# A change to a kernel

A Trainium2 kernel in raw Bass. Each change is traced through the code before it is run; then its result is given, and at the end why.

## The inputs

From the reference program:

~~~python
kernel_name = 'mk_conv_seq_d2_conv_nchw256_7ca1c2'
~~~

The reference program's inputs, by name, type and shape:

~~~text
x: float32 [4, 256, 64, 64]
L0_conv_w1: float32 [16, 256]
L0_conv_b1: float32 [16]
L1_conv_weights: float32 [256, 256, 3, 3]
L1_conv_gamma: float32 [256]
L1_conv_beta: float32 [256]
~~~

## The kernel

This version passes the check below. Parts that the changes do not touch are left out, as marked.

~~~python
from contextlib import ExitStack
import numpy as np
import concourse.bass as bass
from concourse import mybir
F32 = mybir.dt.float32
F32R = mybir.dt.float32r
BF16 = mybir.dt.bfloat16
I16 = mybir.dt.int16
ALU = mybir.AluOpType
ACT = mybir.ActivationFunctionType
AX = mybir.AxisListType
ds = bass.ds
NB, C, H, W = 4, 256, 64, 64
N = H * W
CT = C // 128
KF = 16
KE = 3 * KF
KS = KE + 2
S0 = 64
MT = N // 128
QC = 512
QT = QC // 128
CH = N // QC
NT = NB * CH
GM = 2
G = MT // GM
NG = NT * G
GW = GM * QC
SU = 2 * G
LAG = 24
RP = 3
SL = N // 512
FW = 512
FU = N // (2 * FW)
XP = 6
XB = 3
XG = MT // 4
DEN = 10.0
EPS = 1e-5
TAPS = 9
PW = W + 2
UR = 16
UN = H // UR
UP = UR // 2
VK = 4
VLEN = VK * CT * UP * PW
PADLEN = CT * (UR + 2) * PW
YX = VLEN - 3 * UR * W
def v_view(t):
    return t[:, 0:VLEN].rearrange("p (k c r w) -> p k c r w", k=VK, c=CT, w=PW)
def pad_view(t):
    return t[:, 0:PADLEN // 2].bitcast(BF16).rearrange("p (c r w) -> p c r w", c=CT, w=PW)
def load_x2(sp, x2d, b, to, sems):
    view = x2d.rearrange("(b t p n) -> b t p n", t=CT, p=128, n=N)
    per = UR * W
    for k in range(UN):
        for c in range(CT):
            sp.dma_start(to[:, c, k * per:(k + 1) * per], view[b, c, :, k * per:(k + 1) * per]
                         ).then_inc(sems[k], 16)
def sign_unit(nc, act, b, u, r, r_in, due, pads, signed, tiles=range(CT)):
    lo, hi = max(u * UR - 1, 0), min((u + 1) * UR + 1, H)
    for k in range(lo // UR, (hi - 1) // UR + 1):
        act.wait_ge(r_in[k], due)
    row = lo - (u * UR - 1)
    for c in tiles:
        nc.scalar.activation(pads[u % 2][:, c, row:row + hi - lo, 1:1 + W],
                             r[:, c, lo * W:hi * W].rearrange("p (h w) -> p h w", w=W),
                             ACT.Sign).then_inc(signed, 1)
def transform_unit(nc, pad, v, v_done):
    d = [pad[:, :, k:k + 2 * UP - 1:2, :] for k in range(4)]
    nc.gpsimd.tensor_tensor(v[:, 0], d[0], d[2], ALU.subtract)
    nc.gpsimd.tensor_tensor(v[:, 1], d[1], d[2], ALU.add)
    nc.gpsimd.tensor_tensor(v[:, 2], d[2], d[1], ALU.subtract)
    nc.gpsimd.tensor_tensor(v[:, 3], d[1], d[3], ALU.subtract).then_inc(v_done, 1)
def attention(nc, x, xt, w1r, cols, wn, wt, rd, x2d, T0, shared):
    xn, An, Bn, fw, tab, wk, al, sems = shared
    w_in, w_signed, wk_done, al_done, r0_in, pad_zero, signed, v_done, x2_stored = sems
    pads = [pad_view(fw), pad_view(tab)]
    V = [v_view(An), v_view(Bn)]
    sw = [xn[:, c, TAPS * C:TAPS * C * 3 // 2].bitcast(BF16).rearrange("p (t o) -> p t o", o=C) for c in range(CT)]
    with ExitStack() as ctx:
        def sb(name, shape, dt):
            return ctx.enter_context(nc.sbuf_tensor(name, shape, dt))
        def ps(name, shape, dt=F32):
            return ctx.enter_context(nc.psum_tensor(name, shape, dt))
        def sem(name):
            return ctx.enter_context(nc.semaphore(name))
        T = [T0, sb("T1", [128, N], F32R)]
        U = [sb(f"U{k}", [128, QC], F32R) for k in range(2)]
        xh = sb("xh", [128, MT, C], F32R)
        xl = sb("xl", [128, MT, C], F32R)
        P = sb("P", [128, 2, GW], F32)
        Ph = sb("Ph", [128, RP, GW], F32R)
        Pl = sb("Pl", [128, RP, GW], F32R)
        xres = sb("xres", [128, 2, CT, QC], F32)
        tc = sb("tc", [128, CT, QC], F32)
        R = sb("R", [128, QC], F32)
        tb = sb("tb", [128, CT, QC], F32)
        sr = sb("sr", [128, 32], F32)
        sh = sb("sh", [128, QT], F32R)
        rows_t = sb("rows_t", [128, 32], F32)
        nb = sb("nb", [128, 2, SU], F32)
        bsum = sb("bsum", [128, 2, SU], F32)
        dd = sb("dd", [128, SU], F32)
        wg = sb("wg", [128, SU], F32)
        wd = sb("wd", [128, SU], F32)
        negm = sb("negm", [128, QT], F32)
        den = sb("den", [128, QT], F32)
        col = sb("col", [128, 2], F32)
        Fp = [xn[:, 1, k * FW:(k + 1) * FW] for k in range(2)]
        f1 = [xn[:, 1, (2 + k) * FW:(3 + k) * FW] for k in range(2)]
        hl = [xn[:, 1, (4 + k) * FW:(5 + k) * FW] for k in range(2)]
        w1s = xn[:, 1, 6 * FW:6 * FW + CT * 64].rearrange("p (c k) -> p c k", c=CT)
        xp = [t[:, k * 2048:(k + 1) * 2048].bitcast(F32).rearrange("p (c n) -> p c n", c=CT)
              for t in (An, Bn) for k in range(2)]
        xp += [t[:, 0:1024].rearrange("p (c n) -> p c n", c=CT) for t in (fw, tab)]
        landed = [wk[:, :, :, :, :].rearrange("p c k x o -> p (c k x o)")[
            :, m * 8 * C:(m + 1) * 8 * C].bitcast(F32).rearrange("p (k c) -> p k c", k=4) for m in range(XB)]
        acc_t = [ps(f"acct_{c}", [128, QC]) for c in range(CT)]
        accb = ps("accb", [128, CT * QC])
        acc_b = [accb[:, c * QC:(c + 1) * QC] for c in range(CT)]
        ee = ps("ee", [128, GW])
        scw = ps("scw", [128, GW])
        sc = [scw[:, k * 512:(k + 1) * 512] for k in range(2)]
        wide = [scw, ee, accb]
        w1_in = sem("w1_in")
        col_in = sem("col_in")
        fill_done = sem("fill_done")
        xp_in = [sem(f"xp_in{k}") for k in range(XP)]
        f_filled = sem("f_filled")
        fp_done = sem("fp_done")
        f1_done = sem("f1_done")
        hl_done = sem("hl_done")
        ts_in = [sem(f"ts_in{k}") for k in range(2)]
        te_in = [sem(f"te_in{k}") for k in range(2)]
        us_in = [sem(f"us_in{k}") for k in range(2)]
        ue_in = [sem(f"ue_in{k}") for k in range(2)]
        row_in = sem("row_in")
        s_done = sem("s_done")
        nmax_done = sem("nmax_done")
        bsum_done = sem("bsum_done")
        negm_done = sem("negm_done")
        dd_done = sem("dd_done")
        wg_done = sem("wg_done")
        wd_done = sem("wd_done")
        den_done = sem("den_done")
        shift_h = sem("shift_h")
# ... lines 148 to 155 left out
        e_done = sem("e_done")
        p_done = sem("p_done")
        ph_done = sem("ph_done")
        pl_done = sem("pl_done")
# ... lines 160 to 166 left out
        outer_done = sem("outer_done")
        inner_done = sem("inner_done")
        PA = G * (NT - 1)
        UH = LAG - 2
        def unit_count(v):
            return v + 1 - UH if v >= 2 * UH else v // 2 + 1
        def unit_at(v):
            t, w = divmod(v, SU)
            pair, half = divmod(w, 2)
            j, i = divmod(pair, QT)
            return t, 2 * j + half, i
        HEAD_F = {0: (0, 1, 2), 4: (3,)}
        HEAD_HL = {0: (0, 1), 2: (2,), 4: (3,)}
        steps = [divmod(n, G) for n in range(-LAG, NG)]
        xb = x.rearrange("(b t p n) -> b p t n", t=CT, p=128, n=N)
        def projected(t, g):
            b, q = divmod(t, CH)
            if t >= 0 and b < NB - 1 and 1 <= q <= FU and g == 5:
                return (b + 1) * FU + q - 1
            return None
        def part_groups(t):
            if t == NT - 1:
                return (1, 2, 3, 4, 5, 6)
            if t % CH == 0:
                return (2, 5, 8, 11, 12, 13)
            if t % CH == CH - 1:
                return (1, 2, 3, 6, 9, 12)
            return (1, 3, 5, 7, 12, 13)
        def split_at(t, g):
            b, q = divmod(t, CH)
            if t < 0 or q not in (0, CH - 1):
                return None
            n = g + (G if q == 0 else 0) - 3
            nxt = b if q == 0 else b + 1
            if n % 3 == 2 or not 0 <= n // 3 < XG or not 0 < nxt < NB:
                return None
            return 2 * (nxt * XG + n // 3) + n % 3
        block = ctx.enter_context(nc.Block())
        @block.sync
        def _(sp):
            def load_piece(s):
                if s >= XP:
                    sp.wait_ge(f_filled, 2 * ((s - XP) // 2 + 1))
                b, sl = divmod(s, SL)
                sp.dma_start(xp[s % XP], xb[b, :, :, sl * 512:(sl + 1) * 512]).then_inc(xp_in[s % XP], 16)
            def load_xt(m):
                if m >= XB:
                    sp.wait_ge(xl_done, 2 * (m - XB + 1))
                at = m * (4 * 128 * C)
                sp.dma_start(landed[m % XB].rearrange("p k c -> p (k c)"),
                             xt[at:at + 4 * 128 * C].rearrange("(p n) -> p n", p=128)).then_inc(xt_in[m % XB], 16)
            def load_res(t):
                b, q = divmod(t, CH)
                if t >= 2:
                    sp.wait_ge(x2_stored, 16 * (t - 1))
                sp.dma_start(xres[:, t % 2], xb[b, :, :, q * QC:(q + 1) * QC]).then_inc(xres_in[t % 2], 16)
            def f_rows(s):
                b, k = divmod(s, FU)
                if b >= 2:
                    sp.wait_ge(e_done, (b - 1) * CH * G)
                sp.wait_ge(hl_done, s + 1)
                for base, landed_in in ((S0, ts_in), (0, te_in)):
                    for j in range(2):
                        at = (2 * k + j) * 512
                        sp.dma_start(T[b % 2][base:base + KS, at:at + 512].bitcast(F32),
                                     hl[s % 2][j * S0:j * S0 + KS, :]).then_inc(landed_in[s % 2], 16)
            def scan_rows(t):
# ... lines 234 to 239 left out
                if t >= 2:
                    sp.wait_ge(s_done, unit_count(SU * (t - 1) - 1))
                    sp.wait_ge(ue_in[t % 2], 16 * (t // 2))
                if t < 2:
                    src, row, s = hl[0], t * S0, slice(0, QC)
                else:
                    src, row, s = T[b % 2].bitcast(F32), S0, slice(q * QC, (q + 1) * QC)
                for to, at in ((0, 0), (1, 2), (2, 1)):
                    sp.dma_start(U[t % 2][S0 + to * KF:S0 + (to + 1) * KF, :].bitcast(F32),
                                 src[row + at * KF:row + (at + 1) * KF, s]).then_inc(us_in[t % 2], 16)
            def energy_rows(t):
                sp.wait_ge(us_in[t % 2], 48 * (t // 2 + 1))
                if t >= 2:
                    sp.wait_ge(e_done, G * (t - 1))
                sp.dma_start(U[t % 2][0:KE, :].bitcast(F32), U[t % 2][S0:S0 + KE, :].bitcast(F32)).then_inc(ue_in[t % 2], 16)
            def shift_rows(t):
                sp.wait_ge(row_done, t + 1)
                for j in range(4):
                    sp.dma_start(U[t % 2][KE:KS, :].bitcast(F32).rearrange("k (i c) -> k i c", i=QT)[
                        :, :, j * 32:(j + 1) * 32], rows_t[j * 32:j * 32 + 2 * QT, :]).then_inc(row_in, 16)
                if t >= 1:
                    sp.wait_ge(r_in, 16 * t)
                for j in range(4):
                    sp.dma_start(rd.rearrange("(i c) -> i c", i=QT)[:, j * 32:(j + 1) * 32],
                                 rows_t[j * 32 + 2 * QT:j * 32 + 3 * QT, :]).then_inc(rd_out, 16)
            def load_r(t):
                sp.wait_ge(rd_out, 64 * (t + 1))
                if t >= 1:
                    sp.wait_ge(top_done, CT * t)
                    sp.wait_ge(scaled, CT * t)
                sp.dma_start(R[:], rd.rearrange("(o n) -> o n", o=1).to_broadcast([128, QC])).then_inc(r_in, 16)
            def store_x2(t):
                b, q = divmod(t, CH)
                sp.wait_ge(x2_done, CT * (t + 1))
                sp.dma_start(x2d.rearrange("(b t p n) -> b p t n", t=CT, p=128, n=N)[b, :, :, q * QC:(q + 1) * QC],
                             xres[:, t % 2]).then_inc(x2_stored, 16)
            sp.dma_start(w1s, w1r.rearrange("(t p) k -> p t k", p=128)).then_inc(w1_in, 16)
            load_piece(0)
# ... lines 278 to 289 left out
            load_res(0)
            for t in range(-1, NT):
                b, q = divmod(t, CH)
                for g in range(G):
                    if g == 1 and 0 <= t + 1 < NT:
                        energy_rows(t + 1)
                    if t == -1 and g in (2, 4, 6, 8, 10):
# ... lines 297 to 320 left out
                    if t == NT - 3 and g == 13:
                        for c in range(CT):
                            sp.dma_start(xn[:, c, 0:TAPS * C], wt[c]).then_inc(w_in, 16)
                    if t == NT - 2 and g == 12:
                        sp.wait_ge(w_signed, CT)
                        for c in range(CT):
                            sp.dma_start(xn[:, c, 0:TAPS * C], wn[c]).then_inc(w_in, 16)
                    if t == NT - 1 and g == 2:
                        sp.wait_ge(al_done, CT)
                        sp.wait_ge(wk_done, 1)
                        sp.wait_ge(row_in, 64 * NT)
                        load_x2(sp, x2d, 0, xn, r0_in)
            store_x2(NT - 2)
            store_x2(NT - 1)
        @block.tensor
        def _(pe):
            held = [None]
            def project(s, bank):
                for k in range(2 * s, 2 * s + 2):
                    pe.wait_ge(xp_in[k % XP], 16 * (k // XP + 1))
                for c in range(CT):
                    for j in range(2):
                        mm = pe.matmul(bank[j * S0:(j + 1) * S0, 0:512], w1s[:, c, :], xp[(2 * s + j) % XP][:, c, :],
                                       start=c == 0, stop=c == CT - 1)
                        if c == CT - 1:
                            mm.then_inc(f_filled, 1)
            def energy(e, k):
                t, g = divmod(e, G)
                b = t // CH
                m = g * GM + k
                return pe.matmul(ee[:, k * QC:(k + 1) * QC], T[b % 2][0:KS, m * 128:(m + 1) * 128],
                                 U[t % 2][0:KS, :], start=True, stop=True)
            def scan(v):
                t, j, i = unit_at(v)
                if v // 2 >= UH + 1:
                    pe.wait_ge(bsum_done, unit_count(v - 2))
                elif v % 2 == 0:
                    pe.wait_ge(bsum_done, (UH - 1) // 3 * 3 + 1)
                pe.matmul(sc[v % 2], U[t % 2][S0:S0 + KE, i * 128:(i + 1) * 128],
                          T[t // CH % 2][S0:S0 + KE, j * 512:(j + 1) * 512], start=True, stop=True).then_inc(s_done, 1)
            def scan_wide(u):
                t, j, i = unit_at(2 * u)
                if u >= 3:
                    pe.wait_ge(bsum_done, u - 2)
                for k in range(2):
                    mm = pe.matmul(wide[u % 3][:, k * 512:(k + 1) * 512],
                                   U[t % 2][S0:S0 + KE, i * 128:(i + 1) * 128],
                                   T[t // CH % 2][S0:S0 + KE, (j + k) * 512:(j + k + 1) * 512], start=True, stop=True)
                mm.then_inc(s_done, 1)
            def attend(t, g, c, i, half):
                k, w, p = ((0, xh, Ph), (0, xl, Ph), (1, xh, Ph), (1, xl, Ph), (0, xh, Pl), (1, xh, Pl))[i]
                s = (t * G + g) % RP
                rows = slice(half * 64, (half + 1) * 64)
                to = (acc_t, acc_b)[half][c]
                return pe.matmul(to[:, :], w[rows, g * GM + k, c * 128:(c + 1) * 128], p[rows, s, k * QC:(k + 1) * QC],
                                 start=g == 0 and i == 0, stop=g == G - 1 and i == 5)
            pe.wait_ge(w1_in, 16)
            for t, g in steps:
# ... lines 379 to 381 left out
                for s in HEAD_F.get(u, ()):
                    if s >= 2:
                        pe.wait_ge(fp_done, s - 1)
                    project(s, acc_t[s % 2])
                if 0 <= e < NG:
                    if e > 0:
                        pe.wait_ge(p_done, e)
                    else:
                        pe.wait_ge(bsum_done, (UH - 2) // 3 * 3 + 2)
                    if e % (G * CH) == 0:
                        for k in range(2):
# ... lines 393 to 396 left out
                    if e % G == 0:
                        pe.wait_ge(ue_in[e // G % 2], 16 * (e // G // 2 + 1))
                        pe.wait_ge(row_in, 64 * (e // G + 1))
                if u < NG:
                    if u % G == 0:
                        pe.wait_ge(us_in[u // G % 2], 48 * (u // G // 2 + 1))
                    if u < G and u % 4 == 0:
                        pe.wait_ge(ts_in[u // 4 % 2], 32 * (u // 8 + 1))
                    elif u % (G * CH) == 0:
                        for k in range(2):
                            pe.wait_ge(ts_in[k], 32 * (u // (G * CH) + 1) * FU // 2)
                if 0 <= e < NG:
                    energy(e, 0)
                if u < UH:
                    scan_wide(u)
                elif u < NG:
                    scan(2 * u)
                if 0 <= e < NG:
                    energy(e, 1).then_inc(e_done, 1)
                if n >= 0:
                    if n < PA:
                        pe.wait_ge(ph_done, n + 1)
                    else:
                        pe.wait_ge(p_done, n + 1)
                    pe.wait_ge(xl_done, 2 * b * XG + g + 1)
                for c in range(CT):
                    if n >= 0:
                        if g == 0 and t > 0:
                            pe.wait_ge(top_done, CT * (t - 1) + c + 1)
                            pe.wait_ge(bot_done, CT * (t - 1) + c + 1)
                        if n == 0 and c == 0:
                            pe.wait_ge(fp_done, FU)
                            pe.wait_ge(bsum_done, (UH - 3) // 3 * 3 + 3)
                        for i in range(6):
                            if c == 0 and i == 4:
                                pe.wait_ge(pl_done, n + 1)
                            bot = attend(t, g, c, i, 1)
                            top = attend(t, g, c, i, 0)
                            if i == 5 and c == 0 and g == G - 1:
                                bot.then_inc(acc_done, 1)
                                top.then_inc(acc_done, 1)
                            if i == 5 and c == CT - 1:
                                bot.then_inc(av_done, 1)
                                top.then_inc(av_done, 1)
                    if c == 0 and UH <= u < NG:
                        scan(2 * u + 1)
                    if c == 0 and projected(t, g) is not None:
                        pe.wait_ge(p_done, e + 1)
                        project(projected(t, g), ee)
                        held[0] = (fp_done, projected(t, g) + 1)
        @block.scalar
        def _(act):
            def exps(e):
                act.wait_ge(e_done, e + 1)
                if e >= 2:
                    act.wait_ge(pl_done, e - 1)
                mm = nc.scalar.activation(P[:, e % 2, :], ee[:], ACT.Exp)
                if e < PA:
                    mm.then_inc(p_done, 1)
                else:
                    act.wait_ge(av_done, 2 * (e - RP + 1))
                    nc.scalar.activation(Ph[:, e % RP, :], ee[:], ACT.Exp).then_inc(p_done, 1)
            def block_sum(v, to):
                t, j, i = unit_at(v)
                w = j * QT + i
                act.wait_ge(nmax_done, unit_count(v))
                nc.scalar.activation(to, to, ACT.Exp, bias=nb[:, t % 2, w:w + 1],
                                     accum_out=bsum[:, t % 2, w:w + 1]).then_inc(bsum_done, 1)
            def copy_bottom(t, c):
                if c == 0:
                    act.wait_ge(acc_done, 2 * (t + 1))
                else:
                    act.wait_ge(av_done, 2 * G * (t + 1))
                if t > 0:
                    act.wait_ge(x2_done, CT * (t - 1) + c + 1)
                nc.scalar.copy(tb[:, c, :], acc_b[c][:]).then_inc(bot_done, 1)
            def copy_f(s, bank):
                act.wait_ge(f_filled, 2 * (s + 1))
                if s >= 2:
                    act.wait_ge(hl_done, s - 1)
                nc.scalar.activation(Fp[s % 2][0:S0 + KS, :], bank[0:S0 + KS, 0:512], ACT.Identity,
                                     bias=col[0:S0 + KS, 0:1]).then_inc(fp_done, 1)
# ... lines 479 to 481 left out
            for t, g in steps:
# ... lines 483 to 486 left out
                if g == 0 and t >= 1:
                    copy_bottom(t - 1, 1)
                if 0 <= e < NG:
                    exps(e)
                if u < UH:
                    block_sum(2 * u, wide[u % 3][:])
                elif u < NG:
                    block_sum(2 * u, sc[0])
                if g == G - 1 and 0 <= t < NT - 1:
                    copy_bottom(t, 0)
                if UH <= u < NG:
                    block_sum(2 * u + 1, sc[1])
                if g == 8 and 0 <= t + 1 < NT:
                    act.wait_ge(dd_done, t + 2)
                    nc.scalar.activation(wg[:], dd[:], ACT.Exp).then_inc(wg_done, 1)
                if projected(t, g) is not None:
                    copy_f(projected(t, g), ee)
                h = split_at(t, g)
                if h is not None:
# ... lines 506 to 509 left out
                    nc.scalar.copy(xh[:, 2 * k:2 * k + 2, :], landed[m % XB][:, 2 * p:2 * p + 2, :]).then_inc(xh_done, 1)
                if t == NT - 2 and g in (8, 10):
                    c = g // 2 - 4
                    act.wait_ge(w_in, 16 * CT)
                    nc.scalar.activation(sw[c].rearrange("p t o -> p (t o)"), xn[:, c, 0:TAPS * C],
                                         ACT.Sign).then_inc(w_signed, 1)
                if t == NT - 1 and 7 <= g < 11:
                    k, c = divmod(g - 7, CT)
                    act.wait_ge(pad_zero, 2)
                    sign_unit(nc, act, 0, k, xn, r0_in, 32, pads, signed, (c,))
        @block.vector
        def _(dve):
# ... lines 522 to 534 left out
            def block_max(v, of):
                t, j, i = unit_at(v)
                w = j * QT + i
                dve.wait_ge(s_done, unit_count(v))
                nc.vector.tensor_reduce(nb[:, t % 2, w:w + 1], of, AX.X, ALU.max,
                                        negate=True).then_inc(nmax_done, 1)
            def lower(e):
                if e < PA:
                    dve.wait_ge(ph_done, e + 1)
                else:
                    dve.wait_ge(p_done, e + 1)
                if e >= RP:
                    dve.wait_ge(av_done, 2 * (e - RP + 1))
                nc.vector.tensor_tensor(Pl[:, e % RP, :], P[:, e % 2, :], Ph[:, e % RP, :].bitcast(F32),
                                        ALU.subtract).then_inc(pl_done, 1)
            def scale_top(t, c):
                dve.wait_ge(r_in, 16 * (t + 1))
                if c == 0:
                    dve.wait_ge(acc_done, 2 * (t + 1))
                else:
                    dve.wait_ge(av_done, 2 * G * (t + 1))
                if t > 0:
                    dve.wait_ge(joined, CT * (t - 1) + c + 1)
                nc.vector.tensor_tensor(tc[:, c, :], acc_t[c][:], R[:], ALU.mult).then_inc(top_done, 1)
            def finish(c):
                t = NT - 1
                d = CT * t + c
                scale_top(t, c)
# ... lines 563 to 571 left out
            def row_max(t):
                dve.wait_ge(nmax_done, unit_count(SU * (t + 1) - 1))
                if t > 0:
                    dve.wait_ge(stat_done, t)
                nc.vector.tensor_reduce(negm[:], nb[:, t % 2, :].rearrange("p (j i) -> p i j", i=QT), AX.X,
                                        ALU.min).then_inc(negm_done, 1)
                dve.wait_ge(negm_done, t + 1)
                nc.vector.tensor_copy(sh[:], negm[:]).then_inc(shift_h, 1)
                nc.vector.tensor_tensor(dd[:].rearrange("p (j i) -> p j i", i=QT),
                                        negm[:].rearrange("p (o i) -> p o i", o=1).to_broadcast([128, SL, QT]),
                                        nb[:, t % 2, :].rearrange("p (j i) -> p j i", i=QT),
                                        ALU.subtract).then_inc(dd_done, 1)
            def row_weights(t):
                dve.wait_ge(wg_done, t + 1)
                dve.wait_ge(bsum_done, unit_count(SU * (t + 1) - 1))
                nc.vector.scalar_tensor_tensor(wd[:], wg[:], DEN, bsum[:, t % 2, :], ALU.mult, ALU.mult
                                               ).then_inc(wd_done, 1)
                if t > 0:
                    dve.wait_ge(row_done, t)
                dve.wait_ge(shift_h, t + 1)
                nc.vector.tensor_copy(sr[:, 0:QT], sh[:].bitcast(F32))
                nc.vector.tensor_tensor(sr[:, QT:2 * QT], negm[:], sh[:].bitcast(F32), ALU.subtract)
            def row_sum(t):
                dve.wait_ge(wd_done, t + 1)
                nc.vector.tensor_reduce(den[:], wd[:].rearrange("p (j i) -> p i j", i=QT), AX.X,
                                        ALU.add).then_inc(den_done, 1)
                dve.wait_ge(den_done, t + 1)
                nc.vector.reciprocal(sr[:, 2 * QT:3 * QT], den[:]).then_inc(stat_done, 1)
                dve.wait_ge(stat_done, t + 1)
                if t > 0:
                    dve.wait_ge(row_in, 64 * t)
                    dve.wait_ge(rd_out, 64 * t)
                nc.vector.transpose(rows_t[:], sr[:]).then_inc(row_done, 1)
            def make_weights(c, part):
                rows = [sw[c][:, 3 * k:3 * k + 3, :] for k in range(3)]
                if part == 0:
                    dve.wait_ge(w_signed, c + 1)
                    dve.wait_ge(xl_done, 2 * NB * XG)
                    nc.vector.tensor_copy(wk[:, c, 0, :, :], rows[0])
                    nc.vector.tensor_copy(wk[:, c, 3, :, :], rows[2])
                    nc.vector.tensor_tensor(wk[:, c, 1, :, :], rows[0], rows[2], ALU.add).then_inc(outer_done, 1)
                if part == 1:
                    dve.wait_ge(outer_done, c + 1)
                    nc.vector.tensor_tensor(wk[:, c, 2, :, :], wk[:, c, 1, :, :], rows[1],
                                            ALU.subtract).then_inc(inner_done, 1)
                if part == 2:
                    dve.wait_ge(inner_done, c + 1)
                    last = nc.vector.tensor_tensor(wk[:, c, 1, :, :], wk[:, c, 1, :, :], rows[1], ALU.add)
                    if c == CT - 1:
                        last.then_inc(wk_done, 1)
            dve.wait_ge(col_in, 16)
            dve.wait_ge(fill_done, 3)
            for t, g in steps:
# ... lines 625 to 630 left out
                if u < UH:
                    block_max(2 * u, wide[u % 3][:])
                elif u < NG:
                    block_max(2 * u, sc[0])
                if 0 <= e - 1 < NG:
                    lower(e - 1)
                if g == G - 1 and 0 <= t < NT - 1:
                    scale_top(t, 0)
                if g == G - 1 and t == NT - 1:
                    finish(0)
                if UH <= u < NG:
                    block_max(2 * u + 1, sc[1])
                if g == 7 and 0 <= t + 1 < NT:
                    row_max(t + 1)
                if g == 9 and 0 <= t + 1 < NT:
                    row_weights(t + 1)
                if g == 10 and 0 <= t + 1 < NT:
                    row_sum(t + 1)
                if projected(t, g) is not None:
                    split_f(projected(t, g))
                if t == NT - 2 and 9 <= g < 9 + 3 * CT:
                    make_weights(*divmod(g - 9, 3))
                if t == NT - 1 and g in (0, 1):
                    dve.wait_ge(w_in, 16 * 2 * CT)
                    c = g
                    nc.vector.tensor_reduce(al[:, c:c + 1], xn[:, c, 0:TAPS * C], AX.X, ALU.add,
                                            apply_absolute_value=True).then_inc(al_done, 1)
            finish(1)
        @block.gpsimd
        def _(pool):
            nc.gpsimd.memset(sr[:], 0.0).then_inc(fill_done, 1)
            nc.gpsimd.memset(nb[:], 1e30).then_inc(fill_done, 1)
            nc.gpsimd.memset(bsum[:], 0.0).then_inc(fill_done, 1)
            def lower_x(h):
                m, p = divmod(h, 2)
                k = h % (2 * XG)
                tiles = slice(2 * k, 2 * k + 2)
                if m < XG:
                    pool.wait_ge(xt_in[m % XB], 16 * (m // XB + 1))
                    nc.gpsimd.tensor_copy(xh[:, tiles, :], landed[m % XB][:, 2 * p:2 * p + 2, :]).then_inc(xh_done, 1)
                pool.wait_ge(xh_done, h + 1)
                nc.gpsimd.tensor_tensor(xl[:, tiles, :], landed[m % XB][:, 2 * p:2 * p + 2, :],
                                        xh[:, tiles, :].bitcast(F32), ALU.subtract).then_inc(xl_done, 1)
            def round_p(e):
                pool.wait_ge(p_done, e + 1)
                if e >= RP:
                    pool.wait_ge(av_done, 2 * (e - RP + 1))
                nc.gpsimd.tensor_copy(Ph[:, e % RP, :], P[:, e % 2, :]).then_inc(ph_done, 1)
            def scale_bottom(t, c):
                pool.wait_ge(r_in, 16 * (t + 1))
                pool.wait_ge(bot_done, CT * t + c + 1)
                nc.gpsimd.tensor_tensor(tb[:, c, :], tb[:, c, :], R[:], ALU.mult).then_inc(scaled, 1)
            def join(t, c):
                pool.wait_ge(scaled, CT * t + c + 1)
                pool.wait_ge(top_done, CT * t + c + 1)
                nc.gpsimd.tensor_tensor(tb[:, c, :], tb[:, c, :], tc[:, c, :], ALU.add).then_inc(joined, 1)
            def add_x(t, c):
                pool.wait_ge(joined, CT * t + c + 1)
                pool.wait_ge(xres_in[t % 2], 16 * (t // 2 + 1))
                nc.gpsimd.tensor_tensor(xres[:, t % 2, c, :], tb[:, c, :], xres[:, t % 2, c, :],
                                        ALU.add).then_inc(x2_done, 1)
            for h in range(2 * XG):
                lower_x(h)
            for t, g in steps:
                n = t * G + g
                e = n + 2
                if 0 <= e < PA:
                    round_p(e)
                part = None
                if t >= 1 and g in part_groups(t):
                    part = part_groups(t).index(g)
                if part in (0, 1):
                    scale_bottom(t - 1, part)
                if part in (2, 4):
                    join(t - 1, part // 4)
                if part in (3, 5):
                    add_x(t - 1, part // 5)
                h = split_at(*divmod(n - 1, G))
                if h is not None:
                    lower_x(h)
                if t == NT - 2 and g == 4:
                    pool.wait_ge(f_filled, 2 * NB * FU)
                    for k in range(2):
                        nc.gpsimd.memset((fw, tab)[k][:], 0.0).then_inc(pad_zero, 1)
                if t == NT - 1 and g in (9, 12):
                    k = g // 3 - 3
                    pool.wait_ge(signed, CT * (k + 1))
                    transform_unit(nc, pads[k], V[k], v_done)
def convolution(nc, gb, x2d, out, shared):
    SLOT = (0, 1, 2, 0)
    PIECE = UR * W
    NU = NB * UN
    xn, An, Bn, fw, tab, wk, al, sems = shared
    w_in, w_signed, wk_done, al_done, r0_in, pad_zero, signed, v_done, x2_stored = sems
    pads = [pad_view(fw), pad_view(tab)]
    wk_flat = wk[:, :, :, :, :].rearrange("p c k x o -> p (c k x o)")
    spare = [fw[:, 0:PIECE], tab[:, 0:PIECE]]
    homes = [t[:, m * 2 * PIECE:(m + 1) * 2 * PIECE].bitcast(F32) for t in (Bn, An, wk_flat) for m in range(2)] + spare
    with ExitStack() as ctx:
        def sb(name, shape, dt):
            return ctx.enter_context(nc.sbuf_tensor(name, shape, dt))
        def sem(name):
            return ctx.enter_context(nc.semaphore(name))
        xr = [xn, sb("xr1", [128, CT, N], F32), sb("xr2", [128, CT, N], F32)]
        Yv = sb("Yv", [128, CT * NB * N + YX], I16)
        Y = [Yv[:, o * NB * N:(o + 1) * NB * N] for o in range(CT)]
        late = CT * NB * N - 3 * PIECE
        V = [v_view(An), v_view(Bn), v_view(Yv[:, late:late + VLEN].bitcast(BF16))]
        m1 = sb("m1", [128, CT, UP * W], I16)
        plus = sb("plus", [128, UP * W], I16)
        minus = sb("minus", [128, UP * W], I16)
        none = sb("none", [128, CT, 1, PW], BF16)
        g2 = sb("g2", [128, 4], F32)
        st = sb("st", [128, CT, NU * 2, 6], F32)
        mv = sb("mv", [128, CT, 2], F32)
        sm = sb("sm", [128, 12, CT], F32)
        eps = sb("eps", [128, 1], F32)
        pm = [[ctx.enter_context(nc.psum_tensor(f"pm{o}_{k}", [128, UP * W], F32)) for k in range(VK)]
              for o in range(CT)]
        g_in = sem("g_in")
        r_in = [r0_in] + [[sem(f"r_in{slot}_{k}") for k in range(UN)] for slot in (1, 2)]
        m_filled = sem("conv_filled")
        m1_done = sem("m1_done")
        half_done = sem("half_done")
        y_done = sem("y_done")
        edge_done = sem("edge_done")
        none_done = sem("none_done")
        stats_done = sem("stats_done")
        eps_done = sem("eps_done")
        step = sem("step")
        aggregated = sem("aggregated")
        root_in = sem("root_in")
        root_done = sem("root_done")
        coef_done = sem("coef_done")
        home_in = [sem(f"home_in{h}") for h in range(2 * UN)]
        shift_added = sem("shift_added")
        r_dve = sem("r_dve")
        r_pool = sem("r_pool")
        stored = sem("stored")
        block = ctx.enter_context(nc.Block())
        SM = (lambda k, c: sm[:, k, c:c + 1])
        places = [(U, o) for U in range(NU - 3) for o in range(CT)]
        places += [(NU - 3, 0), (NU - 2, 0), (NU - 1, 0), (NU - 2, 1), (NU - 3, 1), (NU - 1, 1)]
        NP = len(places)
        LAST0 = NP - 4
        ORDER = (1, 2, 0, 3)
# ... lines 777 to 783 left out
        EARLY = 7
        POOLED = (0, 2, 3, 5, 6)
        @block.sync
        def _(sp):
            sp.dma_start(g2[:], gb).then_inc(g_in, 16)
            load_x2(sp, x2d, 1, xr[1], r_in[1])
            load_x2(sp, x2d, 2, xr[2], r_in[2])
            sp.wait_ge(signed, CT * UN)
            sp.wait_ge(x2_stored, 16 * NT)
            load_x2(sp, x2d, 3, xr[0], r_in[0])
            view = x2d.rearrange("(b t p n) -> b t p n", t=CT, p=128, n=N)
            def load_home(h):
                c, k = divmod(h, UN)
                sp.dma_start(homes[h], view[0, c, :, k * PIECE:(k + 1) * PIECE]).then_inc(home_in[h], 16)
            for n, (b, c, k, r) in enumerate(pieces):
                if n == 4:
                    sp.wait_ge(m_filled, (NP - 1) * VK)
                    load_home(0)
                    load_home(1)
                if n == 7:
                    sp.wait_ge(m_filled, NP * VK)
                    sp.wait_ge(r_pool, len(POOLED))
                    for h in range(2, 2 * UN):
                        load_home(h)
                if n in POOLED:
                    sp.wait_ge(r_pool, POOLED.index(n) + 1)
                else:
                    sp.wait_ge(r_dve, n + 1 - sum(m < n for m in POOLED))
                sp.dma_start(out[b, c * 128:(c + 1) * 128, k * PIECE:(k + 1) * PIECE], r).then_inc(stored, 16)
            sp.wait_ge(stored, 16 * len(pieces))
        @block.gpsimd
        def _(pool):
            nc.gpsimd.memset(none[:], 0.0).then_inc(none_done, 1)
            pool.wait_ge(none_done, 1)
            edges = 0
            for U in range(2, NU):
                u = U % UN
                if U == 2:
                    pool.wait_ge(x2_stored, 16 * NT)
                if U >= 3:
                    pool.wait_ge(m_filled, (U - 2) * (VK * CT))
                if u in (0, UN - 1):
                    pool.wait_ge(v_done, U - 1)
                if u == 0:
                    nc.gpsimd.tensor_tensor(pads[0][:, :, 0:1, :], none[:], none[:], ALU.add).then_inc(edge_done, 1)
                    edges += 1
                    pool.wait_ge(edge_done, edges)
                if u == UN - 1:
                    nc.gpsimd.tensor_tensor(pads[1][:, :, UR + 1:UR + 2, :], none[:], none[:],
                                            ALU.add).then_inc(edge_done, 1)
                    edges += 1
                    pool.wait_ge(edge_done, edges)
                pool.wait_ge(signed, U * CT + CT)
                transform_unit(nc, pads[u % 2], V[U % 3], v_done)
            for j, n in enumerate(POOLED):
                b, c, k, r = pieces[n]
                pool.wait_ge(shift_added, n + 1)
                pool.wait_ge(r_in[SLOT[b]][k], 64 if b == 3 else 32)
                nc.gpsimd.tensor_tensor(r, spare[j % 2], r, ALU.add).then_inc(r_pool, 1)
        @block.scalar
        def _(act):
            def copy_m(i):
                act.wait_ge(m_filled, VK * i + 1)
                if i >= 2:
                    act.wait_ge(half_done, 2 * (i - 1))
                nc.scalar.copy(m1[:, i % 2, :], pm[i % 2][1][:]).then_inc(m1_done, 1)
            def root(c):
                act.wait_ge(root_in, c + 1)
                nc.scalar.activation(SM(3, c), SM(2, c), ACT.Sqrt, bias=eps[:]).then_inc(root_done, 1)
            def add_shift(n):
                b, c, k, r = pieces[n]
                act.wait_ge(coef_done, c + 1)
                if n in POOLED:
                    j = POOLED.index(n)
                    act.wait_ge(v_done, NU)
                    if j >= 2:
                        act.wait_ge(r_pool, j - 1)
                    nc.scalar.activation(spare[j % 2], Y[c][:, b * N + k * PIECE:b * N + (k + 1) * PIECE], ACT.Identity,
                                         bias=SM(9, c), scale=SM(7, c)).then_inc(shift_added, 1)
                    return
                if b:
                    act.wait_ge(r_in[SLOT[b]][k], 64 if b == 3 else 32)
                else:
                    act.wait_ge(home_in[c * UN + k], 16)
                nc.scalar.activation(r, r, ACT.Identity, bias=SM(9, c)).then_inc(shift_added, 1)
            for i, (U, o) in enumerate(places):
                S = i // CT + 2
                if i % CT == 0 and S < NU:
                    b, u = divmod(S, UN)
                    act.wait_ge(v_done, S - 1)
                    sign_unit(nc, act, b, u, xr[SLOT[b]], r_in[SLOT[b]], 64 if b == 3 else 32, pads, signed)
                copy_m(i)
                if i == LAST0 + 1:
                    root(0)
                    for n in range(3):
                        add_shift(n)
                if i == LAST0 + 2:
                    for n in range(3, 6):
                        add_shift(n)
                if i == LAST0 + 3:
                    for n in range(6, 9):
                        add_shift(n)
            root(1)
            for n in range(9, len(pieces)):
                add_shift(n)
        @block.tensor
        def _(pe):
            pe.wait_ge(wk_done, 1)
            for i, (U, o) in enumerate(places):
                pe.wait_ge(v_done, U + 1)
                if i >= 2:
                    pe.wait_ge(y_done, i - 1)
                for k in ORDER:
                    for c in range(CT):
                        for dx in range(3):
                            mm = pe.matmul(pm[i % 2][k][:], wk[:, c, k, dx, o * 128:(o + 1) * 128],
                                           V[U % 3][:, k, c, :, dx:dx + W],
                                           start=c == 0 and dx == 0, stop=c == CT - 1 and dx == 2)
                    mm.then_inc(m_filled, 1)
        @block.vector
        def _(dve):
            nc.vector.memset(eps[:], EPS).then_inc(eps_done, 1)
            dve.wait_ge(al_done, CT)
            dve.wait_ge(g_in, 16)
            dve.wait_ge(eps_done, 1)
            count = [0]
            def then(ins):
                count[0] += 1
                ins.then_inc(step, 1)
                dve.wait_ge(step, count[0])
            then(nc.vector.tensor_scalar(sm[:, 0, :], al[:], 1.0 / (C * TAPS), None, ALU.mult))
            then(nc.vector.tensor_tensor(sm[:, 1, :], sm[:, 0, :], sm[:, 0, :], ALU.mult))
            then(nc.vector.tensor_tensor(sm[:, 5, :], sm[:, 0, :], g2[:, 0:2], ALU.mult))
            def output(i):
                U, o = places[i]
                p = pm[i % 2]
                rows = Y[o][:, U * PIECE:(U + 1) * PIECE].rearrange("p (r two w) -> p r two w", two=2, w=W)
                dve.wait_ge(m1_done, i + 1)
                dve.wait_ge(m_filled, i * VK + 2)
                nc.vector.tensor_tensor(plus[:], p[2][:], m1[:, i % 2, :], ALU.add).then_inc(half_done, 1)
                nc.vector.tensor_tensor(minus[:], m1[:, i % 2, :], p[2][:], ALU.subtract).then_inc(half_done, 1)
                dve.wait_ge(half_done, 2 * i + 2)
                dve.wait_ge(m_filled, i * VK + 3)
                nc.vector.scalar_tensor_tensor(
                    rows[:, :, 0, :], plus[:].rearrange("p (r w) -> p r w", w=W), 0.5,
                    p[0][:].rearrange("p (r w) -> p r w", w=W), ALU.mult, ALU.add)
                dve.wait_ge(m_filled, i * VK + 4)
                nc.vector.scalar_tensor_tensor(
                    rows[:, :, 1, :], minus[:].rearrange("p (r w) -> p r w", w=W), 0.5,
                    p[3][:].rearrange("p (r w) -> p r w", w=W), ALU.mult, ALU.subtract).then_inc(y_done, 1)
                dve.wait_ge(y_done, i + 1)
                for k in range(2):
                    at = U * PIECE + k * 512
                    nc.vector.bn_stats(st[:, o, U * 2 + k, :], Y[o][:, at:at + 512]).then_inc(stats_done, 1)
            def coefficients(c, seen):
                dve.wait_ge(stats_done, seen)
                nc.vector.bn_aggr(mv[:, c, :], st[:, c, :, :].rearrange("p a s -> p (a s)")).then_inc(aggregated, 1)
                dve.wait_ge(aggregated, c + 1)
                nc.vector.tensor_tensor(SM(2, c), SM(1, c), mv[:, c, 1:2], ALU.mult).then_inc(root_in, 1)
                dve.wait_ge(root_done, c + 1)
                then(nc.vector.reciprocal(SM(4, c), SM(3, c)))
                then(nc.vector.tensor_tensor(SM(7, c), SM(5, c), SM(4, c), ALU.mult))
                then(nc.vector.tensor_tensor(SM(8, c), SM(7, c), mv[:, c, 0:1], ALU.mult))
                nc.vector.tensor_tensor(SM(9, c), g2[:, 2 + c:3 + c], SM(8, c), ALU.subtract).then_inc(coef_done, 1)
            def scale_add(n):
                b, c, k, r = pieces[n]
                dve.wait_ge(shift_added, n + 1)
                nc.vector.scalar_tensor_tensor(r, Y[c][:, b * N + k * PIECE:b * N + (k + 1) * PIECE],
                                               SM(7, c), r, ALU.mult, ALU.add).then_inc(r_dve, 1)
            for i in range(NP):
                output(i)
                if i == LAST0:
                    coefficients(0, 2 * (LAST0 + 1))
                if i == LAST0 + 1:
                    scale_add(1)
                if i == LAST0 + 2:
                    scale_add(4)
            coefficients(1, 2 * NP)
            for n in range(EARLY, len(pieces)):
                scale_add(n)
def build(nc, x, xt, w1r, cols, wn, wt, gb, rd, x2d, out):
    with ExitStack() as ctx:
        def sb(name, shape, dt):
            return ctx.enter_context(nc.sbuf_tensor(name, shape, dt))
        def sem(name):
            return ctx.enter_context(nc.semaphore(name))
        with nc.sbuf_tensor("T0", [128, N], F32R) as T0:
            pass
        xn = sb("xn", [128, CT, N], F32)
        An = sb("An", [128, VLEN], BF16)
        Bn = sb("Bn", [128, VLEN], BF16)
        fw = sb("fw", [128, PADLEN // 2], F32)
        tab = sb("tab", [128, PADLEN // 2], F32)
        wk = sb("wk", [128, CT, VK, 3, C], BF16)
        al = sb("al", [128, CT], F32)
        sems = (sem("w_in"), sem("w_signed"), sem("wk_done"), sem("al_done"),
                [sem(f"r_in0_{k}") for k in range(UN)], sem("pad_zero"), sem("signed"), sem("v_done"),
                sem("x2_stored"))
        shared = (xn, An, Bn, fw, tab, wk, al, sems)
        attention(nc, x, xt, w1r, cols, wn, wt, rd, x2d, T0, shared)
        convolution(nc, gb, x2d, out, shared)
def kernel(x, L0_conv_w1, L0_conv_b1, L1_conv_weights, L1_conv_gamma, L1_conv_beta):
    import concourse.bacc as bacc
    from concourse.bass_utils import run_bass_kernel_spmd as run
    f32 = np.float32
    w1, b1, w = (np.asarray(a) for a in (L0_conv_w1, L0_conv_b1, L1_conv_weights))
    w1r = np.zeros((C, 64), f32)
    cols = np.zeros((128, 2), f32)
    for r, low in enumerate((0, 1, 0)):
        w1r[:, r * KF:(r + 1) * KF] = w1.T
        for base in (0, S0):
            rows = slice(base + r * KF, base + (r + 1) * KF)
            cols[rows, 0] = b1
            cols[rows, 1] = -1.0 if low else 0.0
            cols[base + KE:base + KS, 0] = 1.0
    gb = np.concatenate([np.asarray(a).reshape(CT, 128).T for a in (L1_conv_gamma, L1_conv_beta)], axis=1)
    arrays = {
        "x": np.ascontiguousarray(np.asarray(x).reshape(-1)),
        "xt": np.ascontiguousarray(np.asarray(x).reshape(NB, C, XG, 4, 128).transpose(0, 2, 4, 3, 1).reshape(-1)),
        "w1r": w1r, "cols": cols,
        "wn": np.ascontiguousarray(w.reshape(CT, 128, C * TAPS)),
        "wt": np.ascontiguousarray(w.reshape(C, CT, 128, TAPS).transpose(1, 2, 3, 0).reshape(CT, 128, TAPS * C)),
        "gb": np.ascontiguousarray(gb),
    }
    nc = bacc.Bacc("TRN2", target_bir_lowering=False, num_devices=1)
    args = [nc.dram_tensor(n, a.shape, F32, kind="ExternalInput").ap() for n, a in arrays.items()]
    args.append(nc.dram_tensor("rd", (QC,), F32, kind="Internal").ap())
    args.append(nc.dram_tensor("x2", (NB * C * N,), F32, kind="Internal").ap())
    args.append(nc.dram_tensor("out", (NB, C, N), F32, kind="ExternalOutput").ap())
    build(nc, *args)
    return run(nc, [arrays], core_ids=[0]).results[0]["out"].reshape(NB, C, H, W)
~~~

## The check

Each version is built for the chip and then run in the instruction-level simulator with its race detector on. The run must end, and the outputs must be finite and agree with the reference within bounds. A version can fail by a data race, a semaphore race, a deadlock, NaN or inf, wrong values, a read of memory that it has not written, or a refusal by the build. The simulator fills memory that was never written with NaN and refuses most reads of bytes that still belong to an earlier tile.

## Change 1, to the kernel above

~~~diff
--- before.py
+++ after.py
@@ -73,8 +73,8 @@
     nc.gpsimd.tensor_tensor(v[:, 2], d[2], d[1], ALU.subtract)
     nc.gpsimd.tensor_tensor(v[:, 3], d[1], d[3], ALU.subtract).then_inc(v_done, 1)
 def attention(nc, x, xt, w1r, cols, wn, wt, rd, x2d, T0, shared):
-    xn, An, Bn, fw, tab, wk, al, sems = shared
-    w_in, w_signed, wk_done, al_done, r0_in, pad_zero, signed, v_done, x2_stored = sems
+    xn, An, Bn, fw, tab, wk, al, ee, scw, sems = shared
+    w_in, w_signed, wk_done, al_done, r0_in, pad_zero, signed, v_done, x2_stored, m_filled = sems
     pads = [pad_view(fw), pad_view(tab)]
     V = [v_view(An), v_view(Bn)]
     sw = [xn[:, c, TAPS * C:TAPS * C * 3 // 2].bitcast(BF16).rearrange("p (t o) -> p t o", o=C) for c in range(CT)]
@@ -119,8 +119,6 @@
         acc_t = [ps(f"acct_{c}", [128, QC]) for c in range(CT)]
         accb = ps("accb", [128, CT * QC])
         acc_b = [accb[:, c * QC:(c + 1) * QC] for c in range(CT)]
-        ee = ps("ee", [128, GW])
-        scw = ps("scw", [128, GW])
         sc = [scw[:, k * 512:(k + 1) * 512] for k in range(2)]
         wide = [scw, ee, accb]
         w1_in = sem("w1_in")
@@ -188,10 +186,10 @@
             if t == NT - 1:
                 return (1, 2, 3, 4, 5, 6)
             if t % CH == 0:
-                return (2, 5, 8, 11, 12, 13)
+                return (2, 5, 6, 11, 12, 13)
             if t % CH == CH - 1:
-                return (1, 2, 3, 6, 9, 12)
-            return (1, 3, 5, 7, 12, 13)
+                return (1, 2, 4, 5, 11, 12)
+            return (1, 3, 5, 11, 12, 13)
         def split_at(t, g):
             b, q = divmod(t, CH)
             if t < 0 or q not in (0, CH - 1):
@@ -444,6 +442,17 @@
                         pe.wait_ge(p_done, e + 1)
                         project(projected(t, g), ee)
                         held[0] = (fp_done, projected(t, g) + 1)
+            pe.wait_ge(p_done, NG)
+            pe.wait_ge(bsum_done, unit_count(SU * NT - 1))
+            pe.wait_ge(wk_done, 1)
+            pe.wait_ge(v_done, 1)
+            first = [t[:, k * QC:(k + 1) * QC] for t in (ee, scw) for k in range(2)]
+            for k in (1, 2, 0, 3):
+                for c in range(CT):
+                    for dx in range(3):
+                        mm = pe.matmul(first[k], wk[:, c, k, dx, 0:128], V[0][:, k, c, :, dx:dx + W],
+                                       start=c == 0 and dx == 0, stop=c == CT - 1 and dx == 2)
+                mm.then_inc(m_filled, 1)
         @block.scalar
         def _(act):
             def exps(e):
@@ -720,8 +729,8 @@
     SLOT = (0, 1, 2, 0)
     PIECE = UR * W
     NU = NB * UN
-    xn, An, Bn, fw, tab, wk, al, sems = shared
-    w_in, w_signed, wk_done, al_done, r0_in, pad_zero, signed, v_done, x2_stored = sems
+    xn, An, Bn, fw, tab, wk, al, ee, scw, sems = shared
+    w_in, w_signed, wk_done, al_done, r0_in, pad_zero, signed, v_done, x2_stored, m_filled = sems
     pads = [pad_view(fw), pad_view(tab)]
     wk_flat = wk[:, :, :, :, :].rearrange("p c k x o -> p (c k x o)")
     spare = [fw[:, 0:PIECE], tab[:, 0:PIECE]]
@@ -745,11 +754,10 @@
         mv = sb("mv", [128, CT, 2], F32)
         sm = sb("sm", [128, 12, CT], F32)
         eps = sb("eps", [128, 1], F32)
-        pm = [[ctx.enter_context(nc.psum_tensor(f"pm{o}_{k}", [128, UP * W], F32)) for k in range(VK)]
-              for o in range(CT)]
+        pm = [[t[:, k * QC:(k + 1) * QC] for t in (ee, scw) for k in range(2)],
+              [ctx.enter_context(nc.psum_tensor(f"pm1_{k}", [128, UP * W], F32)) for k in range(VK)]]
         g_in = sem("g_in")
         r_in = [r0_in] + [[sem(f"r_in{slot}_{k}") for k in range(UN)] for slot in (1, 2)]
-        m_filled = sem("conv_filled")
         m1_done = sem("m1_done")
         half_done = sem("half_done")
         y_done = sem("y_done")
@@ -888,8 +896,9 @@
                 add_shift(n)
         @block.tensor
         def _(pe):
-            pe.wait_ge(wk_done, 1)
             for i, (U, o) in enumerate(places):
+                if i == 0:
+                    continue
                 pe.wait_ge(v_done, U + 1)
                 if i >= 2:
                     pe.wait_ge(y_done, i - 1)
@@ -976,10 +985,12 @@
         tab = sb("tab", [128, PADLEN // 2], F32)
         wk = sb("wk", [128, CT, VK, 3, C], BF16)
         al = sb("al", [128, CT], F32)
+        ee = ctx.enter_context(nc.psum_tensor("ee", [128, GW], F32))
+        scw = ctx.enter_context(nc.psum_tensor("scw", [128, GW], F32))
         sems = (sem("w_in"), sem("w_signed"), sem("wk_done"), sem("al_done"),
                 [sem(f"r_in0_{k}") for k in range(UN)], sem("pad_zero"), sem("signed"), sem("v_done"),
-                sem("x2_stored"))
-        shared = (xn, An, Bn, fw, tab, wk, al, sems)
+                sem("x2_stored"), sem("conv_filled"))
+        shared = (xn, An, Bn, fw, tab, wk, al, ee, scw, sems)
         attention(nc, x, xt, w1r, cols, wn, wt, rd, x2d, T0, shared)
         convolution(nc, gb, x2d, out, shared)
 def kernel(x, L0_conv_w1, L0_conv_b1, L1_conv_weights, L1_conv_gamma, L1_conv_beta):
~~~

### Trace

1. Hunks in order.
- `attention` unpacks `ee`, `scw` and `m_filled` from `shared`.
- The `ps("ee")` and `ps("scw")` allocations leave `attention`.
- `part_groups` moves Pool's join and add steps: (2,5,8,11,12,13) to (2,5,6,11,12,13), (1,2,3,6,9,12) to (1,2,4,5,11,12), and (1,3,5,7,12,13) to (1,3,5,11,12,13).
- The tensor stream of `attention` gains four waits and 24 matmuls into `first`, with 4 increments of `m_filled`.
- `convolution` unpacks the same names. `pm[0]` becomes four slices of `ee` and `scw`, and the local `conv_filled` goes.
- The convolution's tensor stream drops `pe.wait_ge(wk_done, 1)` and skips i = 0.
- `build` allocates `ee`, `scw` and `conv_filled`.

2. Constants: N = 4096, MT = 32, G = 16, SU = 32, CH = 8, NT = 32, NG = 512, UH = 22, PA = 496, QC = 512, UP*W = 512. The `shared` tuple has ten entries and both unpacks take ten. The semaphore tuple has ten and both unpacks take ten, in the same order, with `conv_filled` last. Names agree.

3. PSUM space. `ee` and `scw` are 4 KiB per partition each, so four banks. In `attention`, `acct_0`, `acct_1` (one bank each) and `accb` (two) bring it to 8. In `convolution`, four `pm1_k` of one bank bring it to 8. The Trainium skill gives 8 banks of 2 KiB per partition, so both phases fit exactly. Each slice of `ee` and `scw` is 512 fp32 and starts on a bank.

4. Does the early group match the place it replaces? `places[0]` is (0, 0). The old body wrote `pm[0][k]` from `wk[:, c, k, dx, 0:128]` and `V[0][:, k, c, :, dx:dx + W]` in ORDER (1, 2, 0, 3). The new lines use the same operands and order, and `first` equals the new `pm[0]`: ee low, ee high, scw low, scw high. The `start` and `stop` conditions are identical, six matmuls a bank, and `start=True` on the first clears only that bank. `V[0]` in `attention` is `v_view(An)`, the same as in `convolution`.

5. Is the last reader of `ee` finished? The wait is `p_done >= NG`. For e < 496 the first Exp increments; from 496 to 511 the second Exp, into `Ph`, increments. That totals 512, so the wait needs the last Exp of e = 511. The unmarked Exp into `P` for e = 511 precedes it on the ScalarE queue, which the Trainium skill calls strict FIFO. The other readers of `ee` are `copy_f`, whose last projection lies at b = 2, and the wide units u < 22, hundreds of steps earlier. DVE's `lower` reads `P` and `Ph`, not `ee`.

6. Is the last reader of `scw` finished? `unit_count(32*32 - 1)` = unit_count(1023) = 1023 + 1 - 22 = 1002. Increments of `bsum_done`: 22 wide units plus 1024 - 44 = 980 narrow ones, 1002. The wait therefore needs the very last `block_sum`, and that one waits `nmax_done`, so `block_max` on the same half has read it. Closed for both halves and both engines.

7. Are the operands written? `wk_done` is incremented once, on DVE's last `make_weights` step, c = 1 and part 2, at t = 30, g = 14. Earlier writes of `wk` carry other semaphores or none, but sit before it on the DVE queue, strict FIFO by the Trainium skill; the later add also waits `inner_done`. `v_done` reaches 1 when Pool runs `transform_unit` at t = 31, g = 9; the increment sits on its fourth instruction. The first three write other columns of the same 128 partitions. The skill says the eight Pool cores are not mutually ordered, but an instruction completes only when all eight are done. Each core reaches the fourth only after its own share of the first three. The wait thus covers them.

8. Can the added waits close a cycle? All tensor work of the attention comes before them, so nothing in that block that waits on the tensor engine is held. `v_done` needs `signed >= 2`, from ACT at g = 7 and 8 of t = 31. ACT needs `pad_zero` (Pool, t = 30) and `r0_in`, loaded by sync at t = 31, g = 2, after `al_done`, `wk_done` and `row_in`. None of these waits on `m_filled`. No cycle.

9. Bank contention while the added matmuls run: DVE and ACT are draining `acc_t` and `accb` for tile 31 in `finish`. Part of `finish` is left out; its printed start and `scale_top` read the accumulators, which lie in four other banks.

10. Convolution counts. `copy_m(0)` waits `m_filled >= 1`, `output(0)` waits 2, 3, 4, all delivered by the early group. i = 1 brings it to 8, and Pool's U = 3 waits (3 - 2)*8 = 8 before overwriting `V[0]`. The final waits at `NP * VK` still match, since i = 0 contributed 4. Only the tensor engine increments this semaphore. At i = 2, the reuse of `pm[0]` waits `y_done >= 1`. At i = 1 `pm[1]` takes the accumulator banks, with the block boundary between, as for the earlier layout's reuse of attention banks.

11. The dropped `wk_done` wait: the same engine has waited it in the preceding block, and no one rewrites `wk` until `load_home`, behind `m_filled` (NP - 1)*4 or later. `pm[0][k][:]` now slices an access pattern; `acc_b[c][:]` does the same on a slice of `accb`, and splitting 512 into 8 by 64 stays contiguous.

12. `part_groups`. Does any moved part break a chain? Parts 0, 1 and 5 keep their groups in every case, so `scaled` and the completing `x2_done` of each tile come at the same steps. Part 2 moves 8 to 6 and 3 to 4. `join(t-1, 0)` needs `top_done` from DVE at g = 15 of the previous tile and part 0's `scaled`, both earlier. Part 4 moves 9 to 11. The printed readers of `joined` are `add_x` afterwards and `scale_top(t, c)` at g = 15 or later. Part 3 moves 7 to 11 or 6 to 5.

13. Part 3 later: printed waiters on `x2_done` are `copy_bottom(t, 0)` at g = 15 and `store_x2`, which needs both halves and so part 5. Part 3 earlier, at g = 5 of t % 8 = 7: it needs `xres_in` for tile t - 1. Sync's order is left out (lines 297 to 320). `load_res(t-1)` itself needs only tile t - 3 stored, and tile 31's unchanged list already runs part 3 at g = 4 with `load_res(30)`. For t = 7, xres slot 0 needs tile 4 stored, which Pool finished in tile 5. No cycle appears in the printed lines.

14. Do moved parts race over `tb`, `tc` or `xres`? Each part carries its own waits: `joined` before `add_x`, `scaled` and `top_done` before `join`. `copy_bottom` overwrites `tb` only after `x2_done`, and `scale_top` overwrites `tc` only after `joined`. The steps' spacing carries no correctness.

15. Weighing. No certain fault was found. The riskiest new access is the early write of `scw` and `ee` while ACT and DVE finish tile 31; `pe.wait_ge(p_done, NG)` and `pe.wait_ge(bsum_done, unit_count(SU * NT - 1))` close it with counts 512 and 1002. The residual doubt is the hidden sync schedule against Pool's moved steps. The forecast is a pass.

Verdict before the run: it passes the check (chance of passing: 88 in 100).

### Result

The version passed the check. It also gave the right result on a Trainium2 chip.

## Why change 1 passed

A near version read memory that it had not written, or went out of bounds:

~~~text
RuntimeError: Attempt to read data for psum tensor pm0_1 (id: 11) accessed memory that's potentially conflicting with
  - ee (line 85, 
~~~

From that version to this one:

~~~diff
--- before.py
+++ after.py
@@ -74,5 +74,5 @@
     nc.gpsimd.tensor_tensor(v[:, 3], d[1], d[3], ALU.subtract).then_inc(v_done, 1)
 def attention(nc, x, xt, w1r, cols, wn, wt, rd, x2d, T0, shared):
-    xn, An, Bn, fw, tab, wk, al, sems = shared
+    xn, An, Bn, fw, tab, wk, al, ee, scw, sems = shared
     w_in, w_signed, wk_done, al_done, r0_in, pad_zero, signed, v_done, x2_stored, m_filled = sems
     pads = [pad_view(fw), pad_view(tab)]
@@ -120,6 +120,4 @@
         accb = ps("accb", [128, CT * QC])
         acc_b = [accb[:, c * QC:(c + 1) * QC] for c in range(CT)]
-        ee = ps("ee", [128, GW])
-        scw = ps("scw", [128, GW])
         sc = [scw[:, k * 512:(k + 1) * 512] for k in range(2)]
         wide = [scw, ee, accb]
@@ -732,5 +730,5 @@
     PIECE = UR * W
     NU = NB * UN
-    xn, An, Bn, fw, tab, wk, al, sems = shared
+    xn, An, Bn, fw, tab, wk, al, ee, scw, sems = shared
     w_in, w_signed, wk_done, al_done, r0_in, pad_zero, signed, v_done, x2_stored, m_filled = sems
     pads = [pad_view(fw), pad_view(tab)]
@@ -757,6 +755,6 @@
         sm = sb("sm", [128, 12, CT], F32)
         eps = sb("eps", [128, 1], F32)
-        pm = [[ctx.enter_context(nc.psum_tensor(f"pm{o}_{k}", [128, UP * W], F32)) for k in range(VK)]
-              for o in (1, 0)][::-1]
+        pm = [[t[:, k * QC:(k + 1) * QC] for t in (ee, scw) for k in range(2)],
+              [ctx.enter_context(nc.psum_tensor(f"pm1_{k}", [128, UP * W], F32)) for k in range(VK)]]
         g_in = sem("g_in")
         r_in = [r0_in] + [[sem(f"r_in{slot}_{k}") for k in range(UN)] for slot in (1, 2)]
@@ -988,8 +986,10 @@
         wk = sb("wk", [128, CT, VK, 3, C], BF16)
         al = sb("al", [128, CT], F32)
+        ee = ctx.enter_context(nc.psum_tensor("ee", [128, GW], F32))
+        scw = ctx.enter_context(nc.psum_tensor("scw", [128, GW], F32))
         sems = (sem("w_in"), sem("w_signed"), sem("wk_done"), sem("al_done"),
                 [sem(f"r_in0_{k}") for k in range(UN)], sem("pad_zero"), sem("signed"), sem("v_done"),
                 sem("x2_stored"), sem("conv_filled"))
-        shared = (xn, An, Bn, fw, tab, wk, al, sems)
+        shared = (xn, An, Bn, fw, tab, wk, al, ee, scw, sems)
         attention(nc, x, xt, w1r, cols, wn, wt, rd, x2d, T0, shared)
         convolution(nc, gb, x2d, out, shared)
~~~

The early group ends in `first[k]`, and the next block consumes it without writing it again: at `i == 0` the convolution's tensor stream does `continue`, yet `copy_m(0)` reads `pm[0][1]` and `output(0)` reads banks 2, 0 and 3. Those bytes therefore have to belong to the same tensor when they are read. `build` now allocates `ee` and `scw` outside both phases, and `pm = [[t[:, k * QC:(k + 1) * QC] for t in (ee, scw) for k in range(2)],` makes `pm[0]` equal to `first`.

The near version kept `ee = ps("ee", [128, GW])` inside `attention` and allocated fresh `pm0_k` tensors in `convolution`. Its message names a read of `pm0_1` conflicting with `ee`: the simulator refuses a read under a new name of bytes still held as `ee`. The reader is likely `copy_m(0)`, the first printed read of `pm[0][1]`. The rule comes from the message and the stated check, not from a skill page. No chip run of the near version is shown.

Ordering is the other risk. `pe.wait_ge(p_done, NG)` needs 496 + 16 = 512 increments, and the `bsum_done` wait needs 22 + 980 = 1002, so the drains of `ee` and `scw` have ended. `wk_done` and `v_done` cover the operands.

The trace in hindsight. The forecast was right. Step 4, with `first` equal to the new `pm[0]`, and steps 5 and 6, with 512 and 1002, decide it. Step 4 names the tensors, but no step asked what a read of the same banks under another tensor's name would do, the point the near version failed on; step 3 only counted banks.

Step 13 is false in "printed waiters on `x2_done` are `copy_bottom(t, 0)` at g = 15 and `store_x2`": `copy_bottom(t - 1, 1)` at g = 0 also waits, for 2(t - 1), which part 5 of the previous tile completes, so the conclusion stands.

Step 9 is unsupported in "DVE and ACT are draining": `finish` is defined in the DVE stream, and no printed ACT line drains the accumulators of tile 31, since `copy_bottom(t, 0)` runs only for `t < NT - 1` and `copy_bottom(t - 1, 1)` ends with tile 30. Its conclusion, four other banks, stands. Step 9 rested on left-out parts of `finish`, step 13 on the hidden sync schedule; step 5 did not mention `split_f`, also left out. The pass settles the schedule doubt for this run.

To carry over. When a result is written in one phase and read in the next without a rewrite, check that both phases reach the PSUM bytes through one tensor allocated around both, and that waits cover the last earlier readers of those banks.
